# A change to a kernel

A Trainium2 kernel in raw Bass. Each change is traced through the code before it is run; then its result is given, and at the end why.

## The inputs

From the reference program:

~~~python
kernel_name = 'mk_conv_preact_d2_conv_nchw64_r2_66e8d2'
~~~

The reference program's inputs, by name, type and shape:

~~~text
x: float32 [16, 32, 64, 64]
L0_conv_w: float32 [32, 32, 3, 3]
L0_conv_b: float32 [32]
L0_conv_w_child: float32 [32, 32, 3, 3]
L0_conv_b_child: float32 [32]
L0_conv_gate: float32 [1]
L1_conv_dictionary: float32 [512, 256]
~~~

## The kernel

This version passes the check below. Parts that the changes do not touch are left out, as marked.

~~~python
import numpy as np
import concourse.bass as bass
import concourse.mybir as mybir
from contextlib import ExitStack
F32 = mybir.dt.float32
BF16 = mybir.dt.bfloat16
U32 = mybir.dt.uint32
ALU = mybir.AluOpType
ACT = mybir.ActivationFunctionType
AX = mybir.AxisListType
def build_program(nc, x_in, w_in, b_in, wc_in, bc_in, gate_in, dict_in, out):
    IMAGES, C, H, W = x_in.shape
    P = 128
    ATOM_DIM, ATOMS = dict_in.shape
    PATCH = 4
    GR = H // PATCH
    PIX = GR * W
    PAD_W = W + 2
    STEPS = 5
    IMG_R = 4
    ROUNDS = IMAGES // IMG_R
    TILES = 4
    CHUNKS = ATOMS // P
    TAPS = 9
    HALF = PIX // 2
    GN_EPS = 1e-5
    DIAG_EPS = 1e-5
    SCALE_EPS = 1e-5
    NORM_EPS = 1e-10
    JUNK = 6
    ctx = ExitStack()
    with ctx:
        def sb(name, shape, dt=F32):
            return ctx.enter_context(nc.sbuf_tensor(name, shape, dt))
        def sem(name):
            return ctx.enter_context(nc.semaphore(name))
        gram_dram = nc.dram_tensor("gram", [ATOMS, ATOMS], F32, kind="Internal").ap()
        ident = sb("ident", [P, P])
        ones = sb("ones", [P, P])
        same_channel = sb("same_channel", [P, P])
        center = sb("center", [P, P])
        iota = sb("iota", [P, ATOMS])
        rank = sb("rank", [P, 8])
        w_taps = sb("w_taps", [P, 3, P])
        w_mid = sb("w_mid", [P, IMG_R, P])
# ... lines 46 to 52 left out
        xa = sb("xa", [P, IMG_R, GR + 1, PAD_W])
        bn_x = sb("bn_x", [P, IMG_R, 3, 6])
        bn_1 = sb("bn_1", [P, IMG_R, 2, 6])
# ... lines 56 to 61 stand in the diff
        rows = [sb(f"rows{s}", [P, STEPS - 1, TILES, ATOMS]) for s in range(2)]
        diag = [sb(f"diag{s}", [P, TILES, STEPS - 1, P]) for s in range(2)]
        junk = sb("junk", [P, JUNK, ATOMS], BF16)
        top = [sb(f"top{s}", [P, TILES, 8]) for s in range(2)]
        top_i = [sb(f"top_i{s}", [P, TILES, 8], U32) for s in range(2)]
        enc = [sb(f"enc{s}", [P, TILES, 8]) for s in range(2)]
        free = [sb(f"free{s}", [P, TILES, 8, STEPS - 1]) for s in range(2)]
        keep = [sb(f"keep{s}", [P, TILES, 8]) for s in range(2)]
        best = [sb(f"best{s}", [P, TILES], U32) for s in range(2)]
        idx_u = [sb(f"idx_u{s}", [P, STEPS, TILES], U32) for s in range(2)]
        idx = [sb(f"idx{s}", [P, TILES, STEPS]) for s in range(2)]
        h_at = [sb(f"h_at{s}", [P, TILES]) for s in range(2)]
        g_at = [sb(f"g_at{s}", [P, TILES, STEPS - 1]) for s in range(2)]
        n_inv = [sb(f"n_inv{s}", [P, TILES, STEPS, STEPS]) for s in range(2)]
        prod = [sb(f"prod{s}", [P, TILES, STEPS - 1, STEPS - 1]) for s in range(2)]
        w_vec = [sb(f"w_vec{s}", [P, TILES, STEPS - 1]) for s in range(2)]
        a_vec = [sb(f"a_vec{s}", [P, TILES, STEPS - 1]) for s in range(2)]
        aw = [sb(f"aw{s}", [P, TILES, STEPS - 1]) for s in range(2)]
        d_neg = [sb(f"d_neg{s}", [P, TILES]) for s in range(2)]
        d_k = [sb(f"d_k{s}", [P, TILES]) for s in range(2)]
        rd = [sb(f"rd{s}", [P, TILES, STEPS]) for s in range(2)]
        c_neg = [sb(f"c_neg{s}", [P, TILES]) for s in range(2)]
        dx = [sb(f"dx{s}", [P, TILES, STEPS]) for s in range(2)]
# ... lines 85 to 95 stand in the diff
        h = [ctx.enter_context(nc.psum_tensor(f"h{s}", [P, TILES, ATOMS], F32)) for s in range(2)]
        conv_ps = ctx.enter_context(nc.psum_tensor("conv_ps", [P, 2, HALF], F32))
        back_ps = [ctx.enter_context(nc.psum_tensor(f"back_ps{b}", [P, 2, 2 * P], F32)) for b in range(2)]
# ... lines 99 to 111 left out
        d_t_ps = sem("d_t_ps")
        d_t_done = sem("d_t_done")
# ... lines 114 to 128 stand in the diff
        y_stats_ps = sem("y_stats_ps")
        y_var = sem("y_var")
        y_root = sem("y_root")
        y_params = sem("y_params")
# ... lines 133 to 136 left out
        rows_in = [[sem(f"rows_in{s}_{j}") for j in range(STEPS - 1)] for s in range(2)]
        dx_ready = [sem(f"dx_ready{s}") for s in range(2)]
# ... lines 139 to 150 stand in the diff
        block = ctx.enter_context(nc.Block())
        held = {eng: sem(f"held_{name}") for name, eng in (('pool', nc.gpsimd), ('pe', nc.tensor), ('act', nc.scalar), ('dve', nc.vector))}
        def hold(eng, signal, value):
            eng.wait_ge(signal, value)
            eng.sem_inc(held[eng], 1)
        @block.sync
        def _(sp):
            for i, (w_d, b_d) in enumerate([(w_in, b_in), (wc_in, bc_in)]):
                for q in range(PATCH):
                    part = slice(q * C, (q + 1) * C)
# ... lines 161 to 209 stand in the diff
            def step(ins):
                nonlocal n
                n += 1
                ins.then_inc(pool_step, 1)
                pool.wait_ge(pool_step, n)
            step(nc.gpsimd.memset(ident[:, :], 0.0))
            step(nc.gpsimd.memset(same_channel[:, :], 0.0))
            step(nc.gpsimd.memset(center[:, :], 0.0))
# ... lines 218 to 230 stand in the diff
                for t in range(TILES):
# ... lines 232 to 258 stand in the diff
        def _(pe):
            def mm(dst, lhs, rhs, start, stop, skip=False):
                return nc.tensor.matmul(dst, lhs, rhs, start=start, stop=stop, skip_group_check=skip)
            pe.sem_inc(coef_t_ps, 1)
            pe.wait_ge(const_done, 1)
            pe.wait_ge(w_sum_ready, 1)
            mm(conv_ps[:, 0, 0:2], ones[:, :], w_sum[:, :], True, True).then_inc(w_sum_ps, 1)
# ... lines 266 to 268 left out
            last.then_inc(d_sq_ps, 1)
            def x_sums(f):
                pe.wait_ge(x_stats, f + 1)
                mm(conv_ps[:, 0, 0:2 * IMG_R], same_channel[:, :], st_x[:, :, :].rearrange("p m a -> p (m a)"),
                   True, True).then_inc(x_stats_ps, 1)
# ... lines 274 to 280 left out
            last.then_inc(d_t_ps, 1)
            for k in range(CHUNKS):
                for c in range(PATCH):
                    last = mm(h[0][:, 2 * k, :], d_sb[:, c, k * P:(k + 1) * P], d_sb[:, c, :], c == 0, c == PATCH - 1)
            last.then_inc(gram_ps, 1)
            def y_sums(f):
                pe.wait_ge(y_stats, f + 1)
# ... lines 288 to 310 stand in the diff
                    pe.wait_ge(h_read[s], STEPS * f)
                for t in range(TILES):
                    zt = z[:, 2 * s + t // 2, t % 2 * HALF:(t % 2 + 1) * HALF].rearrange("p (n c) -> p c n", c=PATCH)
                    for c in range(PATCH):
                        last = mm(h[s][:, t, :], zt[:, c, :], d_sb[:, c, :], t % 2 == 0 and c == 0, c == PATCH - 1, True)
                    if t % 2:
                        last.then_inc(h_ready[s], 1)
            def update(r, s, k):
                pe.wait_ge(rows_in[s][k], 16 * TILES * (r + 1))
                for t in range(TILES):
                    pe.wait_ge(diag_ready[s], TILES * (r * (STEPS - 1) + k) + t + 1)
                    for j in range(k + 1):
                        last = mm(h[s][:, t, :], diag[s][:, t, j, :], rows[s][:, j, t, :], False, j == k, True)
                    if t % 2:
                        last.then_inc(h_ready[s], 1)
            def back(r, s):
# ... lines 327 to 338 stand in the diff
                        for c2 in range(2):
                            c = 2 * half + c2
                            if isinstance(n, int):
# ... lines 342 to 348 left out
                        last.then_inc(recon_ps, 1)
# ... lines 350 to 353 left out
            pe.wait_ge(d_t_done, 1)
            for s in range(2):
# ... lines 356 to 365 stand in the diff
                        update(r, s, k)
                        if front:
# ... lines 368 to 382 left out
        def _(act):
            act.wait_ge(w_loaded, 16 * (4 * PATCH + 1))
            nc.scalar.activation(gate[:, 1:2], gate[:, 0:1], ACT.Sigmoid).then_inc(gate_done, 1)
            act.wait_ge(d_loaded, 16 * PATCH)
            nc.scalar.activation(d_tmp[:, :, :], d_sb[:, :, :], ACT.Square).then_inc(d_sq, 1)
            act.wait_ge(d_nrm, 1)
            nc.scalar.activation(d_norm[:, 1, :], d_norm[:, 0, :], ACT.Sqrt).then_inc(d_root, 1)
            def root(ready, done, which, f):
                act.wait_ge(ready, f + 1)
                nc.scalar.activation(gn[:, which, 5, :], gn[:, which, 4, :], ACT.Sqrt).then_inc(done, 1)
# ... lines 393 to 400 stand in the diff
                n = IMG_R * f + m
                hold(act, conv_done, 2 * n + 2)
                for b in range(2):
                    nc.scalar.activation(image_of(x1, n)[:, b * HALF:(b + 1) * HALF], conv_ps[:, b, :], ACT.Identity,
                                         bias=gn[:, 0, 10, m:m + 1]).then_inc(x1_done, 1)
            def norm_y(f, m):
                n = IMG_R * f + m
                if m == 0:
                    act.wait_ge(y_params, f + 1)
                    act.wait_ge(x1_done, 2 * IMG_R * (f + 1))
# ... lines 411 to 414 left out
            def scores(r, s, k):
                for b in range(2):
                    act.wait_ge(h_ready[s], 2 * (STEPS * r + k) + b + 1)
                    if b == 0 and not (isinstance(r, int) and r == 0 and k == 0):
                        act.wait_ge(h_read[s], STEPS * r + k)
                    nc.scalar.activation(score[s][:, 2 * b:2 * b + 2, :], h[s][:, 2 * b:2 * b + 2, :], ACT.Abs
                                         ).then_inc(score_ready[s], 1)
            def diags(r, s, k):
                act.wait_ge(dx_ready[s], (STEPS - 1) * r + k + 1)
                if not (isinstance(r, int) and r == 0 and k == 0):
                    act.wait_ge(h_ready[s], 2 * (STEPS * r + k) + 2)
                for t in range(TILES):
                    for j in range(k + 1):
                        last = nc.scalar.activation(diag[s][:, t, j, :], ident[:, :], ACT.Copy, scale=dx[s][:, t, j:j + 1])
                    last.then_inc(diag_ready[s], 1)
            def out_back(r, s):
                for i in range(2):
# ... lines 432 to 442 stand in the diff
            for k in range(CHUNKS):
# ... lines 444 to 453 stand in the diff
            for s in range(2):
                scores(0, s, 0)
# ... lines 456 to 495 stand in the diff
                    scores(f, 1, 0)
                out_back(r, 0)
# ... lines 498 to 502 left out
        def _(dve):
            v = nc.vector
            n = 0
# ... lines 506 to 521 stand in the diff
                step(v.memset(rank[:, c:c + 1], 1024.0 * (8 - c)))
            for s in range(2):
                step(v.memset(n_inv[s][:, :, :, :], 0.0))
                step(v.memset(rd[s][:, :, :], 1.0))
            sync()
            for s in range(2):
                for k in range(STEPS):
# ... lines 529 to 535 stand in the diff
                    g += rows_
                sync()
                step(v.bn_aggr(out=st_x[:, m, :], in_=bn_x[:, m, :, :]))
            def to_moments(st, done, which):
                sync()
                step(v.tensor_tensor(gn[:, which, 0, :], st[:, :, 0], st[:, :, 0], ALU.mult))
                sync()
                n_before = n
                step(v.tensor_tensor(st[:, :, 1], st[:, :, 1], gn[:, which, 0, :], ALU.add))
                sync()
                dve.sem_inc(done, 1)
# ... lines 547 to 557 left out
            def norm_params(f, which, root_done, done):
                g = gn[:, which]
                dve.wait_ge(root_done, f + 1)
                step(v.reciprocal(g[:, 6, :], g[:, 5, :]))
                sync()
                step(v.tensor_tensor(g[:, 6, :], g[:, 6, :], g[:, 4, :], ALU.mult))
                sync()
                step(v.tensor_tensor(g[:, 7, :], g[:, 5, :], g[:, 6, :], ALU.add))
                sync()
                step(v.tensor_scalar(g[:, 7, :], g[:, 7, :], 0.5, None, ALU.mult))
                sync()
                step(v.reciprocal(g[:, 8, :], g[:, 7, :]))
                step(v.tensor_scalar(g[:, 10, :], g[:, 1, :], b_eff[:, 0:1], None, ALU.add))
# ... lines 571 to 586 stand in the diff
                src = x1[:, n_img, :] if isinstance(n_img, int) else x1[:, bass.ds(n_img, 1), :].rearrange("p a n -> p (a n)")
                for b in range(2):
# ... lines 589 to 693 stand in the diff
            dve.sem_inc(w_sum_ready, 1)
# ... lines 695 to 713 left out
            step(v.scalar_tensor_tensor(out=b_eff[:, :], in0=b_raw[:, 1:2], scalar=gate[:, 1:2], in1=b_raw[:, 0:1],
                                        op0=ALU.mult, op1=ALU.add))
            sync()
# ... lines 717 to 726 stand in the diff
            dve.sem_inc(w_ready, 1)
# ... lines 728 to 732 left out
            dve.sem_inc(d_nrm, 1)
# ... lines 734 to 745 left out
            for c in range(PATCH):
# ... lines 747 to 754 stand in the diff
            sync()
# ... lines 756 to 759 left out
            dve.sem_inc(gram_sb_done, 1)
# ... lines 761 to 764 left out
            norm_params(0, 1, y_root, y_params)
            def body(r, front):
# ... lines 767 to 820 stand in the diff
_INS = ['x', 'L0_conv_w', 'L0_conv_b', 'L0_conv_w_child', 'L0_conv_b_child', 'L0_conv_gate', 'L1_conv_dictionary']
def kernel(**inputs):
# ... lines 823 to 828 left out
    for name in _INS:
        a = _np.ascontiguousarray(inputs[name])
        arrays[f"in_{name}"] = a
        args.append(nc.dram_tensor(f"in_{name}", a.shape, _mybir.dt.from_np(a.dtype), kind="ExternalInput").ap())
# ... lines 833 to 836 left out
~~~

## The check

Each version is built for the chip and then run in the instruction-level simulator with its race detector on. The run must end, and the outputs must be finite and agree with the reference within bounds. A version can fail by a data race, a semaphore race, a deadlock, NaN or inf, wrong values, a read of memory that it has not written, or a refusal by the build. The simulator fills memory that was never written with NaN and refuses most reads of bytes that still belong to an earlier tile.

## Change 1, to the kernel above

~~~diff
--- before.py
+++ after.py
@@ -56,6 +56,7 @@
         st_x = sb("st_x", [P, IMG_R, 2])
         st_1 = sb("st_1", [P, IMG_R, 2])
         gn = sb("gn", [P, 2, 12, IMG_R])
+        xb = sb("xb", [P, 2, GR, PAD_W])
         x1 = sb("x1", [P, IMAGES, PIX])
         z = sb("z", [P, IMG_R, PIX])
         score = [sb(f"score{s}", [P, TILES, ATOMS]) for s in range(2)]
@@ -85,11 +86,10 @@
         x_neg = [sb(f"x_neg{s}", [P, TILES, STEPS]) for s in range(2)]
         picked = sb("picked", [P, TILES, STEPS, ATOMS])
         coef_t = sb("coef_t", [P, CHUNKS, 2 * P])
-        y = sb("y", [P, 2, PIX])
         w_raw = z[:, 0, 0:2 * C * TAPS].rearrange("p (i n) -> p i n", i=2)
         w_tmp = z[:, 1, 0:3 * C * TAPS].rearrange("p (i n) -> p i n", i=3)
-        d_tmp = y[:, 0, :].rearrange("p (c a) -> p c a", a=ATOMS)
-        d_norm = y[:, 1, :].rearrange("p (c a) -> p c a", a=ATOMS)
+        d_tmp = x1[:, IMAGES - 1, :].rearrange("p (c a) -> p c a", a=ATOMS)
+        d_norm = x1[:, IMAGES - 2, :].rearrange("p (c a) -> p c a", a=ATOMS)
         w_t = z[:, 2, 0:TAPS * C].rearrange("p (t c) -> p t c", c=C)
         gram = coef_t[:, :, :]
         iota_i = junk[:, 0:2, :].rearrange("p a n -> p (a n)").bitcast(U32)
@@ -114,15 +114,15 @@
         gram_ps = sem("gram_ps")
         gram_sb_done = sem("gram_sb_done")
         gram_stored = sem("gram_stored")
-        x_loaded = [sem(f"x_loaded{m}") for m in range(IMG_R)]
+        xa_loaded = [sem(f"xa_loaded{m}") for m in range(IMG_R)]
+        xb_loaded = [sem(f"xb_loaded{m}") for m in range(2)]
         x_stats = sem("x_stats")
         x_stats_ps = sem("x_stats_ps")
         x_var = sem("x_var")
         x_root = sem("x_root")
         x_params = sem("x_params")
         x_normed = sem("x_normed")
-        conv_in = sem("conv_in")
-        conv_turn = sem("conv_turn")
+        w_mid_ready = sem("w_mid_ready")
         conv_done = sem("conv_done")
         x1_done = sem("x1_done")
         y_stats = sem("y_stats")
@@ -139,12 +139,11 @@
         diag_ready = [sem(f"diag_ready{s}") for s in range(2)]
         h_read = [sem(f"h_read{s}") for s in range(2)]
         picked_ready = sem("picked_ready")
-        coef_ready = sem("coef_ready")
         coef_t_ps = sem("coef_t_ps")
         coef_t_done = sem("coef_t_done")
         recon_ps = sem("recon_ps")
         y_done = sem("y_done")
-        y_stored = [sem(f"y_stored{m}") for m in range(IMG_R)]
+        y_stored = sem("y_stored")
         dve_step = sem("dve_step")
         pool_step = sem("pool_step")
         act_step = sem("act_step")
@@ -161,49 +160,55 @@
                     sp.dma_start(w_raw[part, i, :], w_d.rearrange("o i a b -> o (i a b)")).then_inc(w_loaded, 16)
                     sp.dma_start(b_raw[part, i:i + 1], b_d.rearrange("(o i) -> o i", i=1)).then_inc(w_loaded, 16)
             sp.dma_start(gate[:, 0:1], gate_in.rearrange("(a b) -> a b", a=1).to_broadcast([P, 1])).then_inc(w_loaded, 16)
-            def load(f, m):
-                if isinstance(f, int):
-                    src = x_in[IMG_R * f + m]
-                else:
-                    src = x_in[bass.ds(IMG_R * f + m, 1)].rearrange("a c r w -> (a c) r w")
-                sp.dma_start(xa[0:C, m, 1:GR + 1, 1:W + 1], src[:, PATCH - 1:H:PATCH, :]).then_inc(x_loaded[m], 16)
-                for q in range(1, PATCH):
-                    sp.dma_start(xa[q * C:(q + 1) * C, m, 0:GR, 1:W + 1],
-                                 src[:, q - 1:H:PATCH, :]).then_inc(x_loaded[m], 16)
-            for m in range(IMG_R):
-                sp.sem_inc(y_stored[m], 16 * PATCH)
+            def source(n):
+                return x_in[n] if isinstance(n, int) else x_in[bass.ds(n, 1)].rearrange("a c r w -> (a c) r w")
+            def load_a(n, m):
+                src = source(n)
+                for q in range(PATCH - 1):
+                    sp.dma_start(xa[q * C:(q + 1) * C, m, 0:GR, 1:W + 1], src[:, q:H:PATCH, :]).then_inc(xa_loaded[m], 16)
+                sp.dma_start(xa[3 * C:4 * C, m, 1:GR + 1, 1:W + 1], src[:, PATCH - 1:H:PATCH, :]).then_inc(xa_loaded[m], 16)
+            def load_b(n, m):
+                src = source(n)
+                for q in range(PATCH - 1):
+                    sp.dma_start(xb[q * C:(q + 1) * C, m % 2, 0:GR, 1:W + 1], src[:, q + 1:H:PATCH, :]).then_inc(xb_loaded[m % 2], 16)
+                sp.dma_start(xb[3 * C:4 * C, m % 2, 0:GR - 1, 1:W + 1], src[:, PATCH:H:PATCH, :]).then_inc(xb_loaded[m % 2], 16)
             sp.wait_ge(pads_zero, 1)
-            load(0, 0)
-            load(0, 1)
+            load_a(0, 0)
+            load_a(1, 1)
             d_view = dict_in.rearrange("(c r x) a -> r c (x a)", r=PATCH, x=PATCH)
             for q in range(PATCH):
                 sp.dma_start(d_sb[q * C:(q + 1) * C, :, :].rearrange("p x a -> p (x a)"), d_view[q]).then_inc(d_loaded, 16)
-            load(0, 2)
-            load(0, 3)
+            load_a(2, 2)
+            load_a(3, 3)
+            load_b(0, 0)
+            load_b(1, 1)
             sp.wait_ge(gram_sb_done, 1)
             sp.dma_start(gram_dram.rearrange("(k p) a -> p k a", p=P), gram[:, :, :]).then_inc(gram_stored, 16)
-            def loads_ahead(f):
+            def loads_ahead(f, more=True):
                 for m in range(IMG_R):
-                    sp.wait_ge(conv_done, 2 * (IMG_R * (f - 1) + m) + 2)
-                    load(f, m)
+                    n = IMG_R * f + m
+                    if more or m + 2 < IMG_R:
+                        sp.wait_ge(conv_done, 2 * n + 2)
+                        load_b(n + 2, m)
+                    if more:
+                        load_a(n + IMG_R, m)
             def stores(r):
                 for m in range(IMG_R):
-                    sp.wait_ge(y_done, 2 * (IMG_R * r + m) + 4)
-                    if isinstance(r, int):
-                        dst = out[IMG_R * r + m]
-                    else:
-                        dst = out[bass.ds(IMG_R * r + m, 1)].rearrange("a c r w -> (a c) r w")
+                    n = IMG_R * r + m
+                    sp.wait_ge(y_done, 2 * n + 4)
+                    dst = out[n] if isinstance(n, int) else out[bass.ds(n, 1)].rearrange("a c r w -> (a c) r w")
                     for q in range(PATCH):
-                        sp.dma_start(dst[:, q:H:PATCH, :],
-                                     y[q * C:(q + 1) * C, m % 2, :].rearrange("p (g w) -> p g w", w=W)).then_inc(y_stored[m], 16)
-            loads_ahead(1)
+                        part = slice(q * C, (q + 1) * C)
+                        src = x1[part, n, :] if isinstance(n, int) else x1[part, bass.ds(n, 1), :].rearrange("p a n -> p (a n)")
+                        sp.dma_start(dst[:, q:H:PATCH, :], src.rearrange("p (g w) -> p g w", w=W)).then_inc(y_stored, 16)
+            loads_ahead(0)
             with sp.Fori(0, ROUNDS - 2) as r:
-                loads_ahead(r + 2)
+                loads_ahead(r + 1)
                 stores(r)
+            loads_ahead(ROUNDS - 1, False)
             stores(ROUNDS - 2)
             stores(ROUNDS - 1)
-            for m in range(IMG_R):
-                sp.wait_ge(y_stored[m], 16 * PATCH * (ROUNDS + 1))
+            sp.wait_ge(y_stored, 16 * PATCH * IMAGES)
         @block.gpsimd
         def _(pool):
             n = 0
@@ -218,13 +223,13 @@
             step(nc.gpsimd.memset(ones[:, :], 1.0))
             step(nc.gpsimd.iota(iota_i[:, :], pattern=[[1, ATOMS]], base=0, channel_multiplier=0))
             def put_ones(t, offset):
-                step(nc.gpsimd.affine_select(out=t[:, :], in_=t[:, :], compare_op=ALU.not_equal, fill=1.0,
-                                             base=-offset, pattern=[[1, P]], channel_multiplier=-1))
-            put_ones(ident, 0)
+                step(nc.gpsimd.affine_select(out=t, in_=t, compare_op=ALU.not_equal, fill=1.0,
+                                             base=-offset, pattern=[[1, t.shape[1]]], channel_multiplier=-1))
+            put_ones(ident[:, :], 0)
             for q in range(1 - PATCH, PATCH):
-                put_ones(same_channel, q * C)
-            put_ones(center, -C)
-            put_ones(center, P - C)
+                put_ones(same_channel[:, :], q * C)
+            put_ones(center[:, 0:P // 2], 0)
+            put_ones(center[:, P // 2:P], -C)
             nc.gpsimd.tensor_copy(iota[:, :], iota_i[:, :]).then_inc(const_done, 1)
             def gather(r, s, k):
                 hold(pool, idx_ready[s], (STEPS - 1) * r + k + 1)
@@ -232,27 +237,11 @@
                     pool.indirect_dma_start(out=rows[s][:, k, t, :], out_offset=None, in_=gram_dram[:, :],
                                             in_offset=bass.IndirectOffsetOnAxis(ap=idx_u[s][:, k, t:t + 1], axis=0)
                                             ).then_inc(rows_in[s][k], 16)
-            pool_base = n
-            def sum_picked(r, s):
-                for t in range(TILES):
-                    i = 4 * (TILES * s + t)
-                    pool.wait_ge(picked_ready, TILES * (2 * r + s) + t + 1)
-                    base = pool_base + 8 * 4 * r + i
-                    nc.gpsimd.tensor_tensor(picked[:, t, 0, :], picked[:, t, 0, :], picked[:, t, 1, :], ALU.add).then_inc(pool_step, 1)
-                    nc.gpsimd.tensor_tensor(picked[:, t, 2, :], picked[:, t, 2, :], picked[:, t, 3, :], ALU.add).then_inc(pool_step, 1)
-                    pool.wait_ge(pool_step, base + 2)
-                    nc.gpsimd.tensor_tensor(picked[:, t, 0, :], picked[:, t, 0, :], picked[:, t, 2, :], ALU.add).then_inc(pool_step, 1)
-                    pool.wait_ge(pool_step, base + 3)
-                    nc.gpsimd.tensor_tensor(picked[:, t, 0, :], picked[:, t, 0, :], picked[:, t, 4, :], ALU.add).then_inc(pool_step, 1)
-                    pool.wait_ge(pool_step, base + 4)
-                    pool.sem_inc(coef_ready, 1)
             pool.wait_ge(gram_stored, 16)
             def body(r):
                 for k in range(STEPS - 1):
                     for s in range(2):
                         gather(r, s, k)
-                for s in range(2):
-                    sum_picked(r, s)
             with pool.Fori(0, ROUNDS) as r:
                 body(r)
         @block.tensor
@@ -288,23 +277,19 @@
                 mm(conv_ps[:, 0, 0:2 * IMG_R], same_channel[:, :], st_1[:, :, :].rearrange("p m a -> p (m a)"),
                    True, True).then_inc(y_stats_ps, 1)
             def conv(f, m):
-                hold(pe, conv_in, IMG_R * f + m + 1)
-                if not (isinstance(f, int) and f == 0 and m == 0):
-                    hold(pe, x1_done, 2 * (IMG_R * f + m))
-                lo, hi = slice(0, P // 2), slice(P // 2, P)
-                for turn in range(2):
+                n = IMG_R * f + m
+                hold(pe, x_normed, n + 1)
+                hold(pe, w_mid_ready, f + 1)
+                for b in range(2):
+                    if not (isinstance(f, int) and f == 0 and m == 0):
+                        hold(pe, x1_done, 2 * n - 1 + b)
                     for i, kx in enumerate((0, 2, 1)):
                         wk = w_mid[:, m, :] if kx == 1 else w_taps[:, kx, :]
-                        blocks = [(lo, lo, turn, 0), (lo, hi, turn, 1), (hi, lo, 1 - turn, 0), (hi, hi, 1 - turn, 0)]
-                        for rows_in_, rows_out, b, shift in blocks:
-                            g0 = b * GR // 2 + shift
-                            last = mm(conv_ps[rows_out, b, :], wk[rows_in_, rows_out],
-                                      xa[rows_in_, m, g0:g0 + GR // 2, kx:kx + W],
-                                      i == 0 and turn == 0, i == 2 and turn == 1, True)
-                    if turn == 0:
-                        last.then_inc(conv_turn, 1)
-                        hold(pe, conv_turn, IMG_R * f + m + 1)
-                last.then_inc(conv_done, 2)
+                        rows_ = slice(b * GR // 2, (b + 1) * GR // 2)
+                        for half, src in enumerate((xa[:, m], xb[:, m % 2])):
+                            part = slice(half * P // 2, (half + 1) * P // 2)
+                            last = mm(conv_ps[part, b, :], wk[:, part], src[:, rows_, kx:kx + W], i == 0, i == 2, True)
+                    last.then_inc(conv_done, 1)
             def correlate(f, s):
                 pe.wait_ge(z_done, IMG_R * f + 2 * s + 2)
                 if not (isinstance(f, int) and f == 0):
@@ -327,12 +312,13 @@
                 for i in range(2):
                     m = 2 * s + i
                     n = IMG_R * r + m
-                    pe.wait_ge(coef_ready, TILES * (2 * r + s) + 2 * i + 2)
+                    pe.wait_ge(picked_ready, TILES * (2 * r + s) + 2 * i + 2)
                     pe.wait_ge(y_done, 2 * n + 2)
                     for k in range(CHUNKS):
                         for t in range(2):
-                            last = nc.tensor.transpose(back_ps[0][:, k, t * P:(t + 1) * P],
-                                                       picked[:, 2 * i + t, 0, k * P:(k + 1) * P], ident[:, :])
+                            for j in range(STEPS):
+                                last = mm(back_ps[0][:, k, t * P:(t + 1) * P], picked[:, 2 * i + t, j, k * P:(k + 1) * P],
+                                          ident[:, :], k + t + j == 0, j == STEPS - 1, True)
                     last.then_inc(coef_t_ps, 1)
                     pe.wait_ge(coef_t_done, n + 1)
                     for half in (1, 0):
@@ -356,10 +342,10 @@
                 correlate(0, s)
             def body(r, front):
                 f = r + 1
+                if front:
+                    x_sums(f)
                 update(r, 0, 0)
                 update(r, 1, 0)
-                if front:
-                    x_sums(f)
                 m = 0
                 for k in (1, 2):
                     for s in range(2):
@@ -393,8 +379,14 @@
             def norm_x(f, m):
                 if m == 0:
                     act.wait_ge(x_params, f + 1)
-                nc.scalar.activation(xa[:, m, :, 1:W + 1], xa[:, m, :, 1:W + 1], ACT.Identity,
-                                     bias=gn[:, 0, 9, m:m + 1], scale=gn[:, 0, 8, m:m + 1]).then_inc(x_normed, 1)
+                act.wait_ge(xb_loaded[m % 2], 16 * PATCH * (2 * f + m // 2 + 1))
+                bias, scale = gn[:, 0, 9, m:m + 1], gn[:, 0, 8, m:m + 1]
+                inner = slice(0, (PATCH - 1) * C)
+                for part in (xa[:, m, 1:GR], xa[inner, m, 0:1], xb[:, m % 2, 0:GR - 1], xb[inner, m % 2, GR - 1:GR]):
+                    n_part = part.shape[0]
+                    last = nc.scalar.activation(part[:, :, 1:W + 1], part[:, :, 1:W + 1], ACT.Identity,
+                                                bias=bias[0:n_part], scale=scale[0:n_part])
+                last.then_inc(x_normed, 1)
             def image_of(t, n):
                 return t[:, n, :] if isinstance(n, int) else t[:, bass.ds(n, 1), :].rearrange("p a n -> p (a n)")
             def out_conv(f, m):
@@ -432,11 +424,10 @@
                     n = IMG_R * r + 2 * s + i
                     act.wait_ge(coef_t_ps, n + 2)
                     nc.scalar.activation(coef_t[:, :, :], back_ps[0][:, :, :], ACT.Copy, scale=-1.0).then_inc(coef_t_done, 1)
-                    act.wait_ge(y_stored[2 * (1 - s) + i], 16 * PATCH * (r + s + 1))
+                    dst = image_of(x1, n).rearrange("p (n c) -> p c n", c=PATCH)
                     for q, half in enumerate((1, 0)):
                         act.wait_ge(recon_ps, 2 * n + q + 1)
-                        nc.scalar.activation(y[:, i, :].rearrange("p (n c) -> p c n", c=PATCH)[:, 2 * half:2 * half + 2, :],
-                                             back_ps[half][:, :, :], ACT.Copy).then_inc(y_done, 1)
+                        nc.scalar.activation(dst[:, 2 * half:2 * half + 2, :], back_ps[half][:, :, :], ACT.Copy).then_inc(y_done, 1)
             act.sem_inc(y_done, 2)
             root(x_var, x_root, 0, 0)
             act.wait_ge(d_t_ps, 1)
@@ -444,10 +435,12 @@
                 last = nc.scalar.activation(d_t[:, k, :, :].rearrange("p c n -> p (c n)"),
                                             back_ps[k][:, :, :].rearrange("p a n -> p (a n)"), ACT.Copy)
             last.then_inc(d_t_done, 1)
-            for m in range(IMG_R):
-                norm_x(0, m)
+            norm_x(0, 0)
+            norm_x(0, 1)
             for m in range(IMG_R):
                 out_conv(0, m)
+                if m + 2 < IMG_R:
+                    norm_x(0, m + 2)
             root(y_var, y_root, 1, 0)
             for m in range(IMG_R):
                 norm_y(0, m)
@@ -456,40 +449,41 @@
             def body(r, front):
                 f = r + 1
                 diags(r, 0, 0)
+                scores(r, 0, 1)
+                if front:
+                    root(x_var, x_root, 0, f)
                 diags(r, 1, 0)
-                scores(r, 0, 1)
-                if front:
-                    root(x_var, x_root, 0, f)
                 scores(r, 1, 1)
+                if front:
+                    norm_x(f, 0)
                 diags(r, 0, 1)
-                if front:
-                    norm_x(f, 0)
+                scores(r, 0, 2)
+                if front:
                     norm_x(f, 1)
                 diags(r, 1, 1)
-                scores(r, 0, 2)
                 if front:
                     out_conv(f, 0)
                 scores(r, 1, 2)
                 if front:
                     norm_x(f, 2)
+                diags(r, 0, 2)
+                if front:
+                    out_conv(f, 1)
+                scores(r, 0, 3)
+                if front:
                     norm_x(f, 3)
-                diags(r, 0, 2)
-                if front:
-                    out_conv(f, 1)
                 diags(r, 1, 2)
-                scores(r, 0, 3)
                 if front:
                     out_conv(f, 2)
                 scores(r, 1, 3)
                 diags(r, 0, 3)
                 if front:
                     out_conv(f, 3)
+                scores(r, 0, 4)
                 diags(r, 1, 3)
-                scores(r, 0, 4)
+                scores(r, 1, 4)
                 if front:
                     root(y_var, y_root, 1, f)
-                scores(r, 1, 4)
-                if front:
                     for m in range(IMG_R):
                         norm_y(f, m)
                     scores(f, 0, 0)
@@ -506,16 +500,26 @@
             def step(ins):
                 nonlocal n
                 n += 1
-                return ins.then_inc(dve_step, 1)
+                ins.then_inc(dve_step, 1)
+                return n
+            def after(count):
+                dve.wait_ge(dve_step, count)
             def sync():
-                dve.wait_ge(dve_step, n)
+                after(n)
             def restart():
                 nonlocal n
                 sync()
                 dve.sem_clear(dve_step)
                 n = 0
+            for t in (xa, xb):
+                step(v.memset(t[:, :, :, 0:1], 0.0))
+                step(v.memset(t[:, :, :, W + 1:W + 2], 0.0))
+            sync()
             for m in range(IMG_R):
-                step(v.memset(xa[:, m, :, :], 0.0))
+                step(v.memset(xa[3 * C:4 * C, m, 0, :], 0.0))
+                step(v.memset(xa[:, m, GR, :], 0.0))
+            for m in range(2):
+                step(v.memset(xb[3 * C:4 * C, m, GR - 1, :], 0.0))
             sync()
             dve.sem_inc(pads_zero, 1)
             for c in range(8):
@@ -529,7 +533,7 @@
                     step(v.memset(n_inv[s][:, :, k, k:k + 1], 1.0))
             step(v.memset(w_taps[:, :, :], 0.0))
             def x_statistics(f, m):
-                dve.wait_ge(x_loaded[m], 16 * PATCH * (f + 1))
+                dve.wait_ge(xa_loaded[m], 16 * PATCH * (f + 1))
                 g = 0
                 for i, rows_ in enumerate((6, 6, 5)):
                     step(v.bn_stats(out=bn_x[:, m, i, :], in_=xa[:, m, g:g + rows_, 1:W + 1]))
@@ -571,16 +575,12 @@
                 sync()
                 v.scalar_tensor_tensor(out=g[:, 9, :], in0=g[:, 1, :], scalar=-1.0, in1=g[:, 8, :],
                                        op0=ALU.mult, op1=ALU.mult).then_inc(done, 1)
-            def conv_operands(f, m):
-                dve.wait_ge(x_normed, IMG_R * f + m + 1)
-                step(v.memset(xa[0:C, m, 0, 1:W + 1], 0.0))
-                step(v.memset(xa[C:2 * C, m, GR, 1:W + 1], 0.0))
-                step(v.memset(xa[2 * C:3 * C, m, GR, 1:W + 1], 0.0))
-                step(v.memset(xa[3 * C:4 * C, m, GR, 1:W + 1], 0.0))
-                step(v.scalar_tensor_tensor(out=w_mid[:, m, :], in0=center[:, :], scalar=gn[:, 0, 7, m:m + 1],
-                                            in1=w_taps[:, 1, :], op0=ALU.mult, op1=ALU.add))
-                sync()
-                dve.sem_inc(conv_in, 1)
+            def middle_weights(f):
+                for m in range(IMG_R):
+                    c = step(v.scalar_tensor_tensor(out=w_mid[:, m, :], in0=center[:, :], scalar=gn[:, 0, 7, m:m + 1],
+                                                    in1=w_taps[:, 1, :], op0=ALU.mult, op1=ALU.add))
+                after(c)
+                dve.sem_inc(w_mid_ready, 1)
             def y_statistics(f, m):
                 n_img = IMG_R * f + m
                 dve.wait_ge(x1_done, 2 * n_img + 2)
@@ -589,105 +589,130 @@
                     step(v.bn_stats(out=bn_1[:, m, b, :], in_=src[:, b * HALF:(b + 1) * HALF]))
                 sync()
                 step(v.bn_aggr(out=st_1[:, m, :], in_=bn_1[:, m, :, :]))
-            def scan(r, s, k):
+            def scan(r, s, k, other=iter(())):
+                first = []
                 for t in range(TILES):
                     if t % 2 == 0:
                         hold(dve, score_ready[s], 2 * (STEPS * r + k) + t // 2 + 1)
-                    step(v.max(out=top[s][:, t, :], in_=score[s][:, t, :]))
+                    first.append(step(v.max(out=top[s][:, t, :], in_=score[s][:, t, :])))
+                    next(other, None)
                 for t in range(TILES):
-                    dve.wait_ge(dve_step, n - TILES + 1)
+                    after(first[t])
                     step(v.max_index(out=top_i[s][:, t, :], in_max=top[s][:, t, :], in_values=score[s][:, t, :]))
+                    next(other, None)
+                    next(other, None)
+                for _ in other:
+                    pass
             def select(r, s, k):
                 sync()
                 if k == 0:
                     step(v.memset(x_neg[s][:, :, 1:STEPS], 0.0))
                     step(v.tensor_copy(idx_u[s][:, 0, :], top_i[s][:, :, 0]))
-                    step(v.tensor_copy(idx[s][:, :, 0], top_i[s][:, :, 0]))
-                    sync()
+                    c = step(v.tensor_copy(idx[s][:, :, 0], top_i[s][:, :, 0]))
                 else:
                     by_rank = rank[:, :].rearrange("p (a c) -> p a c", a=1).to_broadcast([P, TILES, 8])
-                    step(v.tensor_tensor(enc[s][:, :, :], top_i[s][:, :, :], by_rank, ALU.add))
                     if k == 1:
                         step(v.tensor_tensor(keep[s][:, :, :], top_i[s][:, :, :],
                                              idx[s][:, :, 0:1].to_broadcast([P, TILES, 8]), ALU.not_equal))
+                        c = step(v.tensor_tensor(enc[s][:, :, :], top_i[s][:, :, :], by_rank, ALU.add))
                     else:
                         i8 = top_i[s][:, :, :].rearrange("p t (c a) -> p t c a", a=1).to_broadcast([P, TILES, 8, k])
                         old = idx[s][:, :, 0:k].rearrange("p t (a j) -> p t a j", a=1).to_broadcast([P, TILES, 8, k])
-                        step(v.tensor_tensor(free[s][:, :, :, 0:k], i8, old, ALU.not_equal))
-                        sync()
-                        step(v.tensor_reduce(keep[s][:, :, :], free[s][:, :, :, 0:k], AX.X, ALU.min))
-                    sync()
-                    step(v.tensor_tensor(enc[s][:, :, :], enc[s][:, :, :], keep[s][:, :, :], ALU.mult))
-                    sync()
-                    step(v.tensor_reduce(best[s][:, :], enc[s][:, :, :], AX.X, ALU.max))
-                    sync()
-                    step(v.tensor_scalar(idx_u[s][:, k, :], best[s][:, :], 1023, None, ALU.bitwise_and))
-                    sync()
-                    step(v.tensor_copy(idx[s][:, :, k], idx_u[s][:, k, :]))
-                    sync()
+                        c = step(v.tensor_tensor(free[s][:, :, :, 0:k], i8, old, ALU.not_equal))
+                        step(v.tensor_tensor(enc[s][:, :, :], top_i[s][:, :, :], by_rank, ALU.add))
+                        after(c)
+                        c = step(v.tensor_reduce(keep[s][:, :, :], free[s][:, :, :, 0:k], AX.X, ALU.min))
+                    after(c)
+                    c = step(v.tensor_tensor(enc[s][:, :, :], enc[s][:, :, :], keep[s][:, :, :], ALU.mult))
+                    after(c)
+                    c = step(v.tensor_reduce(best[s][:, :], enc[s][:, :, :], AX.X, ALU.max))
+                    after(c)
+                    c = step(v.tensor_scalar(idx_u[s][:, k, :], best[s][:, :], 1023, None, ALU.bitwise_and))
+                    after(c)
+                    c = step(v.tensor_copy(idx[s][:, :, k], idx_u[s][:, k, :]))
+                after(c)
                 if k < STEPS - 1:
                     dve.sem_inc(idx_ready[s], 1)
+            junk_n = [0]
             def pick(s, t, k, source, dst):
                 if junk_n[0] >= JUNK:
-                    dve.wait_ge(dve_step, n - JUNK + 1)
+                    after(junk_c[junk_n[0] % JUNK])
+                junk_c[junk_n[0] % JUNK] = step(v.scalar_tensor_tensor(
+                    out=junk[:, junk_n[0] % JUNK, :], in0=iota[:, :], scalar=idx[s][:, t, k:k + 1],
+                    in1=source, op0=ALU.is_equal, op1=ALU.mult, accum_out=dst))
                 junk_n[0] += 1
-                step(v.scalar_tensor_tensor(out=junk[:, junk_n[0] % JUNK, :], in0=iota[:, :], scalar=idx[s][:, t, k:k + 1],
-                                            in1=source, op0=ALU.is_equal, op1=ALU.mult, accum_out=dst))
-            junk_n = [0]
-            def extract(r, s, k):
-                for t in range(TILES):
-                    pick(s, t, k, h[s][:, t, :], h_at[s][:, t:t + 1])
+            junk_c = [0] * JUNK
+            def extract(r, s, k, other=iter(())):
                 for j in range(k):
                     if j == k - 1:
                         dve.wait_ge(rows_in[s][j], 16 * TILES * (r + 1))
                     for t in range(TILES):
                         pick(s, t, k, rows[s][:, j, t, :], g_at[s][:, t, j:j + 1])
-                sync()
-                dve.sem_inc(h_read[s], 1)
+                        next(other, None)
+                for t in range(TILES):
+                    pick(s, t, k, h[s][:, t, :], h_at[s][:, t:t + 1])
+                    next(other, None)
+                for _ in other:
+                    pass
             def solve(r, s, k):
                 T = TILES
+                sync()
+                dve.sem_inc(h_read[s], 1)
                 if k > 0:
                     g_b = g_at[s][:, :, 0:k].rearrange("p t (a j) -> p t a j", a=1).to_broadcast([P, T, k, k])
-                    step(v.tensor_tensor(prod[s][:, :, 0:k, 0:k], n_inv[s][:, :, 0:k, 0:k], g_b, ALU.mult))
-                    sync()
-                    step(v.tensor_reduce(w_vec[s][:, :, 0:k], prod[s][:, :, 0:k, 0:k], AX.X, ALU.add))
-                    sync()
-                    step(v.tensor_tensor(a_vec[s][:, :, 0:k], w_vec[s][:, :, 0:k], rd[s][:, :, 0:k], ALU.mult))
-                    sync()
-                    step(v.tensor_tensor(aw[s][:, :, 0:k], a_vec[s][:, :, 0:k], w_vec[s][:, :, 0:k], ALU.mult))
+                    c = step(v.tensor_tensor(prod[s][:, :, 0:k, 0:k], n_inv[s][:, :, 0:k, 0:k], g_b, ALU.mult))
+                    yield
+                    after(c)
+                    c = step(v.tensor_reduce(w_vec[s][:, :, 0:k], prod[s][:, :, 0:k, 0:k], AX.X, ALU.add))
+                    yield
+                    after(c)
+                    c = step(v.tensor_tensor(a_vec[s][:, :, 0:k], w_vec[s][:, :, 0:k], rd[s][:, :, 0:k], ALU.mult))
+                    yield
+                    after(c)
+                    c = step(v.tensor_tensor(aw[s][:, :, 0:k], a_vec[s][:, :, 0:k], w_vec[s][:, :, 0:k], ALU.mult))
                     a_b = a_vec[s][:, :, 0:k].rearrange("p t (a i) -> p t a i", a=1).to_broadcast([P, T, k, k])
-                    step(v.tensor_tensor(prod[s][:, :, 0:k, 0:k],
-                                         n_inv[s][:, :, 0:k, 0:k].rearrange("p t i j -> p t j i"), a_b, ALU.mult))
-                    sync()
-                    step(v.tensor_reduce(d_neg[s][:, :], aw[s][:, :, 0:k], AX.X, ALU.add, negate=True))
-                    step(v.tensor_reduce(n_inv[s][:, :, k, 0:k], prod[s][:, :, 0:k, 0:k], AX.X, ALU.add, negate=True))
-                    sync()
-                    step(v.tensor_scalar(d_k[s][:, :], d_neg[s][:, :], 1.0, DIAG_EPS, ALU.add, ALU.max))
-                    sync()
-                    step(v.reciprocal(rd[s][:, :, k], d_k[s][:, :]))
-                    sync()
-                step(v.scalar_tensor_tensor(out=c_neg[s][:, :], in0=h_at[s][:, :], scalar=-1.0, in1=rd[s][:, :, k],
-                                            op0=ALU.mult, op1=ALU.mult))
-                sync()
+                    c2 = step(v.tensor_tensor(prod[s][:, :, 0:k, 0:k],
+                                              n_inv[s][:, :, 0:k, 0:k].rearrange("p t i j -> p t j i"), a_b, ALU.mult))
+                    yield
+                    after(c)
+                    c = step(v.tensor_reduce(d_neg[s][:, :], aw[s][:, :, 0:k], AX.X, ALU.add, negate=True))
+                    after(c2)
+                    c2 = step(v.tensor_reduce(n_inv[s][:, :, k, 0:k], prod[s][:, :, 0:k, 0:k], AX.X, ALU.add, negate=True))
+                    yield
+                    after(c)
+                    c = step(v.tensor_scalar(d_k[s][:, :], d_neg[s][:, :], 1.0, DIAG_EPS, ALU.add, ALU.max))
+                    yield
+                    after(c)
+                    c = step(v.reciprocal(rd[s][:, :, k], d_k[s][:, :]))
+                    yield
+                    after(c)
+                c = step(v.scalar_tensor_tensor(out=c_neg[s][:, :], in0=h_at[s][:, :], scalar=-1.0, in1=rd[s][:, :, k],
+                                                op0=ALU.mult, op1=ALU.mult))
+                yield
+                after(c)
                 c_b = c_neg[s][:, :].rearrange("p (t a) -> p t a", a=1).to_broadcast([P, T, k + 1])
-                step(v.tensor_tensor(dx[s][:, :, 0:k + 1], n_inv[s][:, :, k, 0:k + 1], c_b, ALU.mult))
-                sync()
+                c = step(v.tensor_tensor(dx[s][:, :, 0:k + 1], n_inv[s][:, :, k, 0:k + 1], c_b, ALU.mult))
+                yield
+                after(c)
                 if k < STEPS - 1:
                     dve.sem_inc(dx_ready[s], 1)
                 if k == 0:
                     step(v.tensor_copy(x_neg[s][:, :, 0], dx[s][:, :, 0]))
                 else:
                     step(v.tensor_tensor(x_neg[s][:, :, 0:k + 1], x_neg[s][:, :, 0:k + 1], dx[s][:, :, 0:k + 1], ALU.add))
-            def scatter(r, s):
+            def scatter(r, s, other=iter(())):
                 sync()
                 for t in range(TILES):
                     if t % 2 == 0:
                         dve.wait_ge(coef_t_ps, IMG_R * r + 1 + (0 if s == 0 else t // 2 + 1))
                     for j in range(STEPS):
-                        last = step(v.tensor_scalar(picked[:, t, j, :], iota[:, :], idx[s][:, t, j:j + 1],
-                                                    x_neg[s][:, t, j:j + 1], ALU.is_equal, ALU.mult))
-                    sync()
+                        c = step(v.tensor_scalar(picked[:, t, j, :], iota[:, :], idx[s][:, t, j:j + 1],
+                                                 x_neg[s][:, t, j:j + 1], ALU.is_equal, ALU.mult))
+                        next(other, None)
+                    after(c)
                     dve.sem_inc(picked_ready, 1)
+                for _ in other:
+                    pass
             dve.wait_ge(w_loaded, 16 * (4 * PATCH + 1))
             step(v.tensor_reduce(w_sum[:, :], w_raw[:, :, :], AX.X, ALU.add, apply_absolute_value=True))
             sync()
@@ -717,10 +742,11 @@
             for tap in range(TAPS):
                 step(v.transpose(w_t[:, tap, :], w_tmp[:, 2, :].rearrange("p (i t) -> p t i", t=TAPS)[:, tap, :]))
             sync()
-            for q in range(PATCH):
-                for p in range(PATCH):
-                    ky = (q - p) % PATCH
-                    if ky < 3:
+            for p in range(PATCH):
+                held_rows = (0, 1, 2, -1) if p < 2 else (1, 2, 3, 4)
+                for q in range(PATCH):
+                    ky = held_rows[q] - p + 1
+                    if 0 <= ky < 3:
                         part = slice(q * C, (q + 1) * C)
                         step(v.tensor_copy(w_taps[part, :, p * C:(p + 1) * C], w_t[part, 3 * ky:3 * ky + 3, :]))
             sync()
@@ -747,8 +773,7 @@
                 step(v.tensor_tensor(d_sb[:, c, :], d_sb[:, c, :], d_norm[:, 2, :], ALU.mult))
             sync()
             dve.sem_inc(d_ready, 1)
-            for m in range(IMG_R):
-                conv_operands(0, m)
+            middle_weights(0)
             dve.wait_ge(gram_ps, 1)
             for k in range(CHUNKS):
                 step(v.tensor_copy(gram[:, k, :], h[0][:, 2 * k, :]))
@@ -767,54 +792,38 @@
                 f = r + 1
                 restart()
                 junk_n[0] = 0
-                scan(r, 0, 0)
-                select(r, 0, 0)
-                scan(r, 1, 0)
-                extract(r, 0, 0)
-                solve(r, 0, 0)
-                select(r, 1, 0)
-                extract(r, 1, 0)
-                solve(r, 1, 0)
-                if front:
-                    for m in range(IMG_R):
-                        x_statistics(f, m)
-                    to_moments(st_x, x_stats, 0)
-                for k in range(1, STEPS):
-                    scan(r, 0, k)
+                nothing = iter(())
+                for k in range(STEPS):
+                    scan(r, 0, k, solve(r, 1, k - 1) if k else nothing)
                     if front and k == 1:
                         variance(f, 0, x_stats_ps, x_var, 1.0 * (GR + 1) * W)
                     if front and k == 4:
+                        y_statistics(f, 3)
+                        to_moments(st_1, y_stats, 1)
+                    select(r, 0, k)
+                    if front and k == 0:
+                        for m in range(IMG_R):
+                            x_statistics(f, m)
+                        to_moments(st_x, x_stats, 0)
+                    extract(r, 0, k, nothing)
+                    if front and k == 1:
+                        norm_params(f, 0, x_root, x_params)
+                        middle_weights(f)
+                    if front and k == 3:
+                        y_statistics(f, 1)
+                    scan(r, 1, k, solve(r, 0, k))
+                    if front and k == 4:
                         variance(f, 1, y_stats_ps, y_var, 1.0 * PIX)
-                    select(r, 0, k)
+                    select(r, 1, k)
+                    if front and k == 3:
+                        y_statistics(f, 2)
+                    extract(r, 1, k, nothing)
+                    if front and k == 4:
+                        norm_params(f, 1, y_root, y_params)
                     if front and k == 2:
                         y_statistics(f, 0)
-                    scan(r, 1, k)
-                    if front and k == 1:
-                        norm_params(f, 0, x_root, x_params)
-                    if front and k == 2:
-                        conv_operands(f, 2)
-                        conv_operands(f, 3)
-                    if front and k == 3:
-                        y_statistics(f, 2)
-                    extract(r, 0, k)
-                    if front and k == 4:
-                        norm_params(f, 1, y_root, y_params)
-                    solve(r, 0, k)
-                    if front and k == 2:
-                        y_statistics(f, 1)
-                    if front and k == 3:
-                        y_statistics(f, 3)
-                        to_moments(st_1, y_stats, 1)
-                    if k == STEPS - 1:
-                        scatter(r, 0)
-                    select(r, 1, k)
-                    extract(r, 1, k)
-                    if front and k == 1:
-                        conv_operands(f, 0)
-                        conv_operands(f, 1)
-                    solve(r, 1, k)
-                    if k == STEPS - 1:
-                        scatter(r, 1)
+                scatter(r, 0, solve(r, 1, STEPS - 1))
+                scatter(r, 1)
             with dve.Fori(0, ROUNDS - 1) as r:
                 body(r, True)
             body(ROUNDS - 1, False)
~~~

### Trace

1. Hunks in order.
- Buffers: `xb [P,2,GR,PAD_W]` added, `y [P,2,PIX]` removed; `d_tmp`/`d_norm` now alias `x1[:, IMAGES-1]`/`x1[:, IMAGES-2]`.
- Semaphores: `xa_loaded`, `xb_loaded[2]`, `w_mid_ready`, scalar `y_stored` replace `x_loaded`, `conv_in`, `conv_turn`, `coef_ready`, the `y_stored` list.
- SP: `load_a`, `load_b`, `loads_ahead`; stores read `x1`.
- Pool: `center` pattern changed; `sum_picked` removed.
- PE: whole-K conv per bank; `back` sums five picks by identity matmuls; `x_sums` moves before `update`.
- ACT: four-part `norm_x`, output into `x1`, new body order.
- DVE: `after`, generator `solve` woven into `scan`/`scatter`, `middle_weights`, tap layout, body order.

2. Space and shapes. `bn_stats` rows 6+6+5 = GR+1, so GR=16; the 64-wide rows give W=64, PIX=1024. `xb` is 2·16·66·4 = 8448 bytes, `y` was 8192. Growth is 256 bytes per partition; the full total is not formable because some allocations are left out.

3. Are all bytes of `xa` and `xb` written? `xa`: q=0..2 fill slots 0..15, slot 16 is memset; q=3 fills 1..16, slot 0 is memset. `xb`: q=0..2 take rows 4g+q+1 in 16 slots; q=3 takes `src[:, 4:64:4]`, 15 rows into 0..14, slot 15 memset. Side columns 0 and 65 are memset in both. `pads_zero` precedes the loads. `norm_x` covers `xa[:,m,1:16]`, `xa[0:96,m,0]`, `xb` 0..14 and `xb[0:96]` slot 15, so no zero pad gains a bias. Slot 16 of q=3 stays raw, but conv reads slots 0..15 only. Closed.

4. Do the taps match? Slots hold rows (0,1,2,-1) in `xa` and (1,2,3,4) in `xb`, relative to 4g. `ky = held_rows[q] - p + 1`: p=0 takes q3,q0,q1 as 0,1,2; p=1 takes q0,q1,q2; p=2 takes q0,q1,q2; p=3 takes q1,q2,q3. Three each. The centre for p=2,3 must be q=1,2: partition = local column+32; `-offset - k + i = 0` with offset -C gives k=i+32. For the lower half k=i. Correct.

5. Conv PSUM. Each `mm` writes 64 partitions × 512 fp32, one bank, with K=128. `start` at i=0 happens separately in quadrants 0-1 and 2-3; the Trainium skill's PSUM page puts the clear at bank × written quadrants, so the halves do not disturb each other. Bank b of image n waits `2*n-1+b`: image n-1's ACT read of bank 0 brings `x1_done` to 2n-1, of bank 1 to 2n. ACT reads only after `conv_done` 2n+2, two increments per image. No overlap in one bank.

6. Loads. `load_b(n+2)` reuses slot m%2 after `conv_done` 2n+2, hence after both halves read it. ACT waits `64*(2f+m//2+1)`: image 0 at 64, image 2 at 128, image 4 (f=1) at 192; only one load per slot is in flight. `load_a(n+4)` waits on the same conv, and DVE waits 64(f+1). In the last round m=0,1 still issue `load_b` for m=2,3 and nothing else. Loop trips 0..ROUNDS-3 run `loads_ahead(1..ROUNDS-2)`, feeding rounds to ROUNDS-1. Closed.

7. `w_mid` overwritten early? `middle_weights(f)` follows DVE's wait for `x1_done` of image 3 of the former round, after its conv. `gn[...,7]` has a `sync` behind it. `after(c)` covers four writes before `w_mid_ready`. Closed.

8. `back`. `picked` holds five picks per tile; out = picked.T @ ident, summed over j. `start` only at k=t=j=0 clears the bank; each other (k,t) region first meets clear bits and overwrites, as the PSUM page allows for disjoint columns. `back_ps[0]` is reused after `y_done` 2n+2, meaning images below n are evacuated. `picked_ready` 4(2r+s)+2i+2 counts tiles; `scatter` waits `coef_t_ps` 4r+1 for s=0, and 4r+2, 4r+3 for s=1, before overwriting. Removing the Pool sum leaves no waiter on `coef_ready` in the printed lines.

9. Output into `x1`. `norm_y` and `y_statistics` of the image came a round earlier. ACT writes columns c=2,3 while PE may still read the image for half 0. The source lines of that matmul are left out; if they read columns by `c`, the bytes are disjoint. The store waits `2*n+4` = 2+2(n+1), and nothing later writes that image. `y_stored` is waited on only at its full total. The aliases in the last two images serve setup, long before the last round's `out_conv`.

10. DVE woven dependencies. `solve` begins with `sync()` and then `h_read`, after `extract`. Chains: prod→w_vec→a_vec→aw and second prod, each behind `after`; second prod is written after w_vec's reduce finished. The `n_inv` reduce waits c2; `d_k` is a later step, and `after(c)` on it covers the reduce. `x_neg` is read by `scatter` behind `sync()`. In `select`, `after(c)` covers enc and keep since both were issued no later than c. Up to nine yields fit in scan's twelve `next` calls; leftovers drain. Seventh pick: slot 0 waits `junk_c[0]`. Closed.

11. `restart` in a repeated trip waits for the n of setup, not of the body. Can this hang, or clear early? The last tile of `scatter(r,1)` has an empty `other`, so `after(c)` waits for the last step; all increments have landed. Scans alone give 80 steps and extracts 120 per body, with solves and 40 scatter steps more, above the printed setup count. Closed on those lines.

12. Deadlock by one front body. PE: x_sums, u00, u10, then u01 c0 u11 c1 u02 c2 u12 c3, per the printed loop with conv left out. `x_stats` comes after `select(r,0,0)`, which needs no update. DVE scan01 needs ACT scores01, before root; `x_var` follows scan01, and solve10 inside it gives `dx_ready[1]` for diags10. norm_x(0) follows `x_params`; c0 follows it. norm_x(2) needs load_b behind c0, which is already issuable. scan11 gives dx for diags01, scan02 for diags11, and so on: each diag comes after the score its scan needs. out_conv0 precedes scores12, out_conv1 scores03, out_conv2 scores13, out_conv3 scores04; DVE asks for statistics only after the matching scan.

13. `y_stats` now comes after scan04. If `y_sums` preceded u03 on PE, that would close a cycle; its position is left out. After u03 or u13 it is free. ACT's y root now follows scores14, and `variance` follows scan14, consistent. `h_read[1]` for step 4 comes in `scatter(r,0)`, which needs only old `coef_t_ps`; scores(f,1,0) can proceed.

14. `score` and `h` reuse: scores(r,s,k+1) waits `h_read` 5r+k+1, raised after scan and extract. `dx[s]` is rewritten by solve k+1 only after a scan that waited for scores behind diags k. New operands: the 96-partition activation starts at partition 0, the 32-partition memsets at 96; dtypes are fp32. No refusal appears.

15. Weighing: no certain fault. The riskiest new access is ACT's write of `x1` under PE's residual read, closed by the `half` split and `recon_ps` as far as printed; next is the y-statistics position. The forecast is a pass.

Verdict before the run: it passes the check (chance of passing: 79 in 100).

### Result

The version passed the check.

## Why change 1 passed

A near version failed with a data race:

~~~text
RaceCondition: Single-core race (core 0)
WRITE(xa) without proper synchronization with prior op WRITE(xa) which is DVE instruction #1, but this WRITE is only synchronized with DVE instructions through #0.
Prior Instruction I-2440 : DVE Memset out=[dt.float32@xa_set:[[4488, 128], [66, 68]]] mode=Const constant=0  update:S[dve_step]++1
Current Instruction I-2444 : DVE Memset out=[dt.float32@xa_set+430848:[[4488, 32], [1, 66]]] mode=Const constant=0  update:S[dve_step]++1
~~~

From that version to this one:

~~~diff
--- before.py
+++ after.py
@@ -481,9 +481,8 @@
                     out_conv(f, 3)
                 scores(r, 0, 4)
-                if front:
-                    root(y_var, y_root, 1, f)
                 diags(r, 1, 3)
                 scores(r, 1, 4)
                 if front:
+                    root(y_var, y_root, 1, f)
                     for m in range(IMG_R):
                         norm_y(f, m)
@@ -516,4 +515,5 @@
                 step(v.memset(t[:, :, :, 0:1], 0.0))
                 step(v.memset(t[:, :, :, W + 1:W + 2], 0.0))
+            sync()
             for m in range(IMG_R):
                 step(v.memset(xa[3 * C:4 * C, m, 0, :], 0.0))
~~~

The most fragile printed place is the pad zeroing on DVE. The loop `for t in (xa, xb):` issues four column memsets. The row memsets after it rewrite corner elements: `xa[3 * C:4 * C, m, 0, :]` spans all 66 columns, so it includes columns 0 and 65, and the `xb` row memset does the same.

The passing version puts `sync()` between the two groups. With `n` at 4 it waits until all four column memsets have counted on `dve_step`. The near version lacks that line.

Its message names the pair. I-2440 writes `[[4488, 128], [66, 68]]`, column 0 in all 4·17 = 68 rows. I-2444 starts at 430848 = 96·4488 and writes 66 elements on 32 partitions. They share the element at row 0, column 0 on partitions 96 to 127.

The rule comes from the message: a later DVE write to shared bytes needs synchronization with the earlier DVE write, and issue order does not supply it. The VectorE page of the Trainium skill supports this only for a same-engine read after a write.

The row memsets are disjoint from one another, and the second `sync()` stands before `pads_zero`, so the loads are covered too. Both memsets store 0.0, so a different value on a chip is unlikely (not run).

The trace in hindsight. The forecast was right. Step 3 established that every pad byte is written and that `pads_zero` precedes the loads, but it never asked whether overlapping column and row memsets are ordered, so the `sync()` that the near version lacks went unexamined. Steps 5, 8, 10 and 12 carried most of the forecast, and their counts hold: nine yields against 4 + 8 = 12 `next` calls, and 80 scan plus 120 extract steps in step 11.

Steps 9, 11, 12 and 13 rested partly on left-out lines: the source columns in `back`, the full setup count, and the places of conv and `y_sums` on PE. The pass settles these doubts for the check.

To carry over. When one whole-buffer memset is replaced by several partial ones on DVE, intersect their regions, corners included, and look for a wait (as here, on the engine's own counter) or an explicit drain between every two that share bytes, even if both write the same constant.
